# A change to a kernel

A Trainium2 kernel in raw Bass. Each change is traced through the code before it is run; then its result is given, and at the end why.

## The inputs

From the reference program:

~~~python
kernel_name = 'mk_seq_postln_d2_jaxref_r8_d6b08e'
~~~

The reference program's inputs, by name, type and shape:

~~~text
L0_attn_embedding: float32 [4, 1024, 128]
L0_attn_Wq: float32 [128, 128]
L0_attn_bq: float32 [128]
L0_attn_Wk: float32 [128, 128]
L0_attn_bk: float32 [128]
L0_attn_Wv: float32 [128, 128]
L0_attn_bv: float32 [128]
L0_attn_Wo: float32 [128, 128]
L0_attn_bo: float32 [128]
L0_ffn_wqkv: float32 [2, 128, 1536]
L0_ffn_q_scale: float32 [2, 64]
L0_ffn_k_scale: float32 [2, 64]
L0_ffn_wo: float32 [2, 512, 128]
L0_ffn_ln_g: float32 [2, 128]
L0_ffn_ln_b: float32 [2, 128]
L0_ffn_w1: float32 [2, 128, 682]
L0_ffn_b1: float32 [2, 682]
L0_ffn_w2: float32 [2, 341, 128]
L0_ffn_b2: float32 [2, 128]
L1_attn_ln_w: float32 [128]
L1_attn_ln_b: float32 [128]
L1_attn_w_q: float32 [128, 128]
L1_attn_w_kv: float32 [128, 256]
L1_attn_w_o: float32 [128, 128]
L1_attn_theta: float32 []
L1_ffn_w_gate: int32 [384, 128]
L1_ffn_w_up: int32 [384, 128]
L1_ffn_w_down: int32 [128, 384]
~~~

## The kernel

This version passes the check below. Parts that the changes do not touch are left out, as marked.

~~~python
from contextlib import ExitStack
import numpy as np
import concourse.bass as bass
from concourse import mybir
ACT = mybir.ActivationFunctionType
ALU = mybir.AluOpType
AX = mybir.AxisListType
F32 = mybir.dt.float32
BF16 = mybir.dt.bfloat16
I32 = mybir.dt.int32
P = 128
B = 4
S = 1024
D = 128
T = B * S
TILES = T // P
CH = 512
# ... lines 18 to 24 left out
WH = 8
WD = 64
INNER = WH * WD
WINDOW = 64
KEYS = WINDOW + P
PAIRS = WH // 2
HALF = WH // 2
HIDDEN = 341
# ... lines 33 to 41 left out
    def __init__(self, eng, sem, per, i, passed=None):
        self.eng, self.sem, self.per, self.i, self.n, self.passed = eng, sem, per, i, 0, passed
# ... lines 44 to 53 left out
class Scope:
# ... lines 55 to 59 left out
    def ps(self, name, shape, dt=F32):
        return self.ctx.enter_context(self.nc.psum_tensor(f"{self.tag}_{name}", shape, dt))
    def sem(self, name):
        handle = self.nc.alloc_semaphore(name=f"{self.tag}_{name}")
        if not self.handles:
            self.signals.callback(self.clear)
        self.handles.append(handle)
        return handle
# ... lines 68 to 71 left out
    def sems(self, name, n=2):
        return [self.sem(f"{name}{k}") for k in range(n)]
# ... lines 74 to 76 left out
class Landing:
    def __init__(self, s, name, per):
        self.sems, self.count = s.sems(name), 16 * per
    def all(self, eng):
        for sem in self.sems:
            eng.wait_ge(sem, self.count)
class Kept:
    LOADS = 8 + 2 * (5 + 14) + 5 + 3
    def __init__(self, nc, ctx, early):
# ... lines 86 to 91 stand in the diff
        self.gain, self.bias = s.sb("gain", [P, 1]), s.sb("bias", [P, 1])
        self.raw = s.sb("raw", [P, 3, 3 * P], I32)
# ... lines 94 to 101 left out
        self.pos = s.sb("pos", [P, S // P])
# ... lines 103 to 116 left out
        self.mixer_in = {"N": s.sb("N", [P, 2, CT, D]), "HT": s.sb("HT", [P, 2, CH]), "mhalf": s.sb("mhalf", [P, CT]),
                         "stats": s.sb("stats", [P, CT, 6]), "mv": s.sb("mv", [P, 2, 2, CT, 2])}
        self.mixer_in.update({n: s.sb(n, [P, 2, 2, CT]) for n in ("veps", "rstd", "shift")})
# ... lines 120 to 125 left out
        self.local = [{"wqkv": s.sb(f"wqkv{n}", [P, 3 * INNER]), "wo": s.sb(f"lwo{n}", [P, PAIRS, D]),
                       "scales": s.sb(f"scales{n}", [P, 2, WD]), "tab": s.sb(f"tab{n}", [P, 4, S // P, WD])} for n in range(2)]
# ... lines 128 to 133 stand in the diff
        def bring(dst, src):
            eng.dma_start(dst, src).then_inc(self.arrived, 16)
# ... lines 136 to 172 left out
    def prepare_tables(self, pool, layer):
        pool.wait_ge(self.arrived, 16 * self.LOADS)
        nc, half_d, k = self.nc, WD // 2, self.local[layer]
        for z in range(2):
            cos, sin = k["tab"][:, 2 * z, :, :], k["tab"][:, 2 * z + 1, :, :]
            g = k["scales"][:, z, :].rearrange("p (a d) -> p a d", a=1)
            nc.gpsimd.tensor_tensor(cos, cos, g.broadcast_to([P, S // P, WD]), ALU.mult).then_inc(self.ready, 1)
# ... lines 180 to 309 left out
    def take_source(self, act, bank):
        act.wait_ge(self.mix_turned, 1)
        self.nc.scalar.copy(self.mixed[:, :], bank).then_inc(self.mix_taken, 1)
# ... lines 313 to 321 left out
    def prepare_casts(self, pool):
# ... lines 323 to 327 left out
        for e in range(2):
            nc.gpsimd.tensor_copy(self.wswap[:, e:D:2], self.wqkv[:, 1 - e:D:2]).then_inc(self.ready, 1)
# ... lines 330 to 338 left out
        last = nc.vector.bn_stats(stats[:, t, :], x[:, t, :])
# ... lines 340 to 342 left out
        last = nc.vector.bn_aggr(mv[:, t, :], stats[:, t, :])
    st.then_wait(last)
    return nc.vector.tensor_scalar(veps[:, :], mv[:, :, 1], EPS, None, ALU.add)
def phase_l0_project(nc, s, kept, a, x, wq, bq, wk, bk, wv, bv, q_parts, k_parts, v_all, zero_rows, zeros_d, operands):
# ... lines 347 to 350 left out
    with s.ctx:
        ident, bvr = kept.ident, kept.mixer_in["N"][:, 0, 0, :]
        w = {n: s.sb("w" + n, [P, D]) for n in "qkv"}
        bias = {n: s.sb("b" + n, [P, 1]) for n in "qk"}
        bqs = s.sb("bqs", [P, 1])
        X = s.sb("X", [P, 2, CT, D])
        XT = s.sb("XT", [P, 2, CH])
# ... lines 358 to 365 stand in the diff
        cleared = s.sem("cleared")
        first_in, batch_in = s.sem("first_in"), s.sem("batch_in")
        x_in = s.sems("x_in")
        x_turned = s.sem("x_turned")
        xt_ready = s.sem("xt_ready")
        made = {n: s.sem("made" + n) for n in "qkv"}
        taken = {n: s.sem("taken" + n) for n in "qkv"}
        split = {n: s.sem("split" + n) for n in "qk"}
        stored = {n: s.sems("stored" + n) for n in "qk"}
        dve_step = s.sem("dve_step")
        with nc.Block() as block:
# ... lines 377 to 402 left out
            def _(sp):
                xr = x.rearrange("b (c t p) d -> (b c) p t d", t=CT, p=P)
                def load(c):
                    if c > 1:
                        sp.wait_ge(x_turned, c - 1)
                    sp.dma_start(X[:, c % 2], xr[c]).then_inc(x_in[c % 2], 16)
# ... lines 409 to 442 left out
            def _(pe):
                def turn(c):
                    pe.wait_ge(x_in[c % 2], 16 * (c // 2 + 1))
                    if c > 1:
                        pe.wait_ge(xt_ready, c - 1)
                    for t in range(CT):
                        last = nc.tensor.transpose(pT[c % 2][:, t * P:(t + 1) * P], X[:, c % 2, t, :], ident[:, :])
                    last.then_inc(x_turned, 1)
                def project(c):
                    pe.wait_ge(xt_ready, c + 1)
                    for n in "qk":
                        if c > 1:
                            pe.wait_ge(taken[n], c - 1)
                        nc.tensor.matmul(pM[n][c % 2][:, :], w[n][:, :], XT[:, c % 2, :], start=True, stop=True).then_inc(made[n], 1)
                    if c > 1:
                        pe.wait_ge(taken["v"], c - 1)
                    if c == 0:
                        pe.wait_ge(v_in, 16 * 2)
                    for t in range(CT):
                        last = nc.tensor.matmul(pM["v"][c % 2][:, t * P:(t + 1) * P], XT[:, c % 2, t * P:(t + 1) * P], w["v"][:, :],
                                                start=True, stop=True)
                    last.then_inc(made["v"], 1)
# ... lines 465 to 473 left out
            def _(act):
# ... lines 475 to 478 left out
                def take_turned(c):
# ... lines 480 to 482 left out
                    nc.scalar.copy(XT[:, c % 2, :], pT[c % 2][:, :]).then_inc(xt_ready, 1)
# ... lines 484 to 540 left out
class ProjectTail:
    ORDER = list(range(0, T // CH, 2)) + list(range(1, T // CH, 2))
    HALF = len(ORDER) // 2
    BY_DVE = 2
    def __init__(self, nc, s, kept, attn, x_in_d, x_out_d, landing, following, pX, pS):
        self.nc, self.kept, self.attn, self.landing, self.following = nc, kept, attn, landing, following
        rows = lambda x: x.rearrange("b (j t p) d -> b j p t d", t=CT, p=P)
# ... lines 548 to 560 stand in the diff
        for i, c in enumerate(self.ORDER):
            sp.dma_start(self.chunks[:, c], self.x_rows[c // 2, c % 2]).then_inc(self.x_in[i], 16)
    def store(self, sp):
        for i, c in enumerate(self.ORDER):
# ... lines 565 to 571 stand in the diff
        nc = self.nc
        nc.gpsimd.memset(r["mhalf"][:, :], -0.5).then_inc(self.half_set, 1)
        bias = self.kept.bo0[:, :].rearrange("p (t d) -> p t d", t=1).broadcast_to([P, CT, D])
        for i, c in enumerate(self.ORDER):
            pool.wait_ge(self.x_in[i], 16)
            nc.gpsimd.tensor_tensor(self.chunks[:, c], self.chunks[:, c], bias, ALU.add).then_inc(self.biased, 1)
        pool.wait_ge(self.half_set, 1)
        for i in range(len(self.ORDER)):
            j = i % 2
            pool.wait_ge(self.var_ready, i + 1)
            if i > 1:
                pool.wait_ge(self.normed, i - 1)
            nc.gpsimd.tensor_tensor(r["rstd"][:, 0, j], r["veps"][:, 0, j], r["mhalf"][:, :], ALU.pow).then_inc(self.rstd_ready, 1)
    def turn(self, pe, i, pT):
        c = self.ORDER[i]
        if i > 1:
            pe.wait_ge(self.at_ready, i - 1)
        for t in range(CT):
            last = self.nc.tensor.transpose(pT[i % 2][:, t * P:(t + 1) * P], self.attn[:, c * CT + t, :], self.kept.ident[:, :])
# ... lines 591 to 598 stand in the diff
        last.then_inc(self.made, 1)
    def take(self, eng, copy, i, pT):
        eng.wait_ge(self.turned, i + 1)
        if i > 1:
            eng.wait_ge(self.made, i - 1)
        copy(self.AT[:, i % 2, :], pT[i % 2][:, :]).then_inc(self.at_ready, 1)
    def normalise(self, act, i):
        r, j, c = self.room, i % 2, self.ORDER[i]
        act.wait_ge(self.shift_ready, i + 1 - self.BY_DVE)
        for t in range(CT):
            last = self.nc.scalar.activation(self.chunks[:, c, t, :], self.chunks[:, c, t, :], ACT.Identity,
                                             bias=r["shift"][:, 0, j, t:t + 1], scale=r["rstd"][:, 0, j, t:t + 1])
        last.then_inc(self.normed, 1)
    def normalise_by_dve(self, dve, i):
        r, j, c = self.room, i % 2, self.ORDER[i]
        dve.wait_ge(self.rstd_ready, i + 1)
# ... lines 615 to 621 stand in the diff
        dve.wait_ge(self.biased, i + 1)
        self.nc.vector.tensor_tensor(x, self.pY[i].rearrange("p (t d) -> p t d", t=CT), x, ALU.add).then_inc(self.added, 1)
        dve.wait_ge(self.added, i + 1)
        if 1 < i < 2 + self.BY_DVE:
            dve.wait_ge(self.normed, i - 1)
        if i >= 2 + self.BY_DVE:
            dve.wait_ge(self.rstd_ready, i - 1)
            dve.wait_ge(self.shift_ready, i - 1 - self.BY_DVE)
        st = Step(dve, self.stats_step, 2, i, self.stats_passed)
        norm_stats(self.nc, dve, st, r["stats"], r["mv"][:, 0, j], r["veps"][:, 0, j], x).then_inc(self.var_ready, 1)
    def shift(self, dve, i):
        r, j = self.room, i % 2
        dve.wait_ge(self.rstd_ready, i + 1)
        if i >= 2 + self.BY_DVE:
            dve.wait_ge(self.normed, i - 1)
        self.nc.vector.scalar_tensor_tensor(r["shift"][:, 0, j], r["mv"][:, 0, j, :, 0], -1.0, r["rstd"][:, 0, j], ALU.mult, ALU.mult)\
            .then_inc(self.shift_ready, 1)
    def tensor_first(self, pe, g, half, pT):
# ... lines 640 to 642 left out
        if at in turns:
            self.turn(pe, turns[at], pT)
        if at in projects:
# ... lines 646 to 676 stand in the diff
            if 0 < i <= self.BY_DVE:
# ... lines 678 to 690 stand in the diff
    HQ = S // 2
    QT = HQ // P
    ROWS = B * QT
    SLOTS = 4
    RING = 3
# ... lines 696 to 701 left out
    with s.ctx:
        ident = kept.ident
        Q, K, V = operands
        E = [s.sb(f"E{j}", [P, B, HQ]) for j in range(SLOTS)]
# ... lines 706 to 710 left out
        O = s.sb("O", [P, HQ])
        OS = s.sb("OS", [P, HQ])
        inv = s.sb("inv", [P, QT, B])
# ... lines 714 to 722 stand in the diff
        exped = s.sems("exped")
        summed = s.sems("summed", SLOTS)
        crossed = s.sem("crossed")
        topped = s.sem("topped")
        folded = s.sems("folded")
        neg_turned = s.sems("neg_turned")
        neg_high = s.sem("neg_high")
        neg_parted = s.sems("neg_parted")
        constants = s.sem("constants")
        neg_split = s.sems("neg_split")
        neg_stored = s.sems("neg_stored")
# ... lines 734 to 737 left out
        normed = s.sem("normed")
        last_inverted, last_normed = s.sem("last_inverted"), s.sem("last_normed")
        tail = ProjectTail(nc, s, kept, attn, a["L0_attn_embedding"], x_out_d, landing, following, pX, pS)
# ... lines 741 to 752 left out
        class Banks:
            def __init__(self):
                self.at, self.last = 0, ["top"] * RING
            def take(self, kind="top"):
                slot, held = self.at % RING, self.last[-RING]
                back = RING - 1 - sum(k != "top" for k in self.last[len(self.last) - RING:])
                self.at += 1
                self.last.append(kind)
                return slot, held, back
# ... lines 762 to 767 left out
        with nc.Block() as block:
# ... lines 769 to 782 left out
            def _(sp):
# ... lines 784 to 794 left out
                def head(h, j):
                    store_neg(1, h, j)
                    if not (isinstance(h, int) and h + 2 >= H):
                        if not (isinstance(h, int) and h + 2 < R):
                            sp.wait_ge(scored[1], 2 * NT * (h + 2 - R + 1))
                        else:
                            sp.wait_ge(v_ready[h + 2], 1)
# ... lines 802 to 878 left out
            def _(pe):
                banks = Banks()
                turned = [None, None]
# ... lines 882 to 915 left out
                def products(n, g, half):
                    if half == 0:
                        for k in range(2):
                            pe.wait_ge(exped[k], NT * n.n + g + 1)
                        if g == 0:
                            pe.wait_ge(o_ready, n.n)
                            pe.wait_ge(v_ready[n.j], n.round + 1)
# ... lines 923 to 926 left out
                    if half == 1:
                        last.then_inc(summed[g % SLOTS], 1)
# ... lines 929 to 948 left out
                def unit(n, before, after, after2):
                    pe.wait_ge(neg_stored[n.z], NEGS * (n.h + 1))
                    for g in range(NT):
# ... lines 952 to 969 left out
                        if g > CLOSE_AT and not after.exists():
                            if g == CLOSE_AT + 1:
                                pe.wait_ge(topped, TOPS * UNITS)
                                pe.wait_ge(normed, UNITS - 2)
                                pe.wait_ge(last_normed, 1)
                            tail.tensor_first(pe, g, 1, tail.banks(banks.at % RING))
                units(unit)
# ... lines 977 to 990 stand in the diff
                kept.sines(act)
                load(act, 1, 1, K, k_parts, 1)
                def take_sums(n):
                    act.wait_ge(summed[LAST], (NT // SLOTS) * (n.n + 1))
                    act.wait_ge(o_turned, n.n)
                    nc.scalar.copy(O[:, :], pO[:, :]).then_inc(o_ready, 1)
                def take_neg(m):
# ... lines 998 to 1000 left out
                    slot, _, _ = banks.take("neg")
                    nc.scalar.copy(negp[m.z][:, :], pX[slot][0:MAX_ROWS * ROWS, 0:P]).then_inc(neg_split[m.z], 1)
                def take_out(n):
                    act.wait_ge(o_turned, n.n + 1)
                    act.wait_ge(normed, n.n)
                    slot, _, _ = banks.take("out")
                    nc.scalar.copy(OS[:, :], pX[slot][:, :]).then_inc(o_taken, 1)
# ... lines 1008 to 1010 left out
                def unit(n, before, after, after2):
                    for g in range(NT):
                        act.wait_ge(summed[g % SLOTS], (NT // SLOTS) * n.n + g // SLOTS)
                        for k in range(2):
                            act.wait_ge(scored[k], NT * n.n + g + 1)
                            nc.scalar.activation(E[g % SLOTS][:, 2 * k:2 * k + 2, :], pS[k][:, :, :], ACT.Exp).then_inc(exped[k], 1)
# ... lines 1017 to 1024 left out
                for n in range(4):
                    kept.take_rows(act, n, n // 2, n % 2, pS[n // 2][:, n % 2, :])
                kept.take_source(act, pO[:, 0:32])
                pass_tops(TOPS)
                take_neg(Unit(0))
                pass_tops(2 * (AHEAD - ROWS))
                units(unit)
# ... lines 1032 to 1038 stand in the diff
                def top(m, q):
                    if q == 0:
                        dve.wait_ge(folded[m.z], m.h)
                    for k in range(2):
                        slot, _, _ = banks.take()
                        dve.wait_ge(crossed, TOPS * m.n + 2 * q + k + 1)
                        nc.vector.tensor_reduce(top2[m.z][:, ROW_ORDER[q], k:k + 1], pX[slot][:, :], AX.X, ALU.max).then_inc(topped, 1)
# ... lines 1046 to 1069 left out
                def norm_from_bank(n, slot, count):
                    dve.wait_ge(o_turned, n.n + 1)
                    if count:
                        dve.wait_ge(last_normed, count)
# ... lines 1074 to 1078 left out
                    nc.vector.tensor_tensor(out, sums[:, :, :, 0:HD], scale, ALU.mult).then_inc(last_normed, 1)
                units(unit)
                slot = banks.at % RING
                tail.vector_first(dve, tail.banks(slot))
                norm_from_bank(Unit(UNITS - 1), slot, 1)
                tail.vector_rest(dve)
class LocalStart:
    def __init__(self, nc, s, kept, x_pad):
        self.nc, self.kept, self.x_pad = nc, kept, x_pad
# ... lines 1088 to 1094 stand in the diff
                cols = slice(half * D // 2, (half + 1) * D // 2)
                sp.dma_start(self.Hs[:, k, cols], self.x_pad[0, k * P + 1 - half:(k + 1) * P + 1 - half, cols]).then_inc(self.h_in[k], 16)
    def turn(self, pe, bank):
        pe.wait_ge(self.h_in[0], 32)
        self.nc.tensor.transpose(bank[:, 0:P], self.Hs[:, 0, :], self.kept.ident[:, :]).then_inc(self.turned, 1)
    def take(self, act, bank):
        act.wait_ge(self.turned, 1)
        self.nc.scalar.copy(self.HT[:, 0, :], bank[:, 0:P]).then_inc(self.ht_ready, 1)
# ... lines 1103 to 1108 left out
class FfnFeed:
    def __init__(self, nc, room, s, mids, first_rows, weights):
# ... lines 1111 to 1114 left out
        self.h_in, self.x_in = s.sems("h_in_f"), s.sems("x_in_f")
        self.mhalf_set, self.in_step, self.stats_passed = s.sem("mhalf_set_f"), s.sem("in_step"), s.sem("stats_passed")
        self.var_in, self.rstd_in, self.h_normed, self.turned, self.ht_ready = (
            s.sem(n) for n in ("var_in", "rstd_in", "h_normed", "turned_f", "ht_ready_f"))
# ... lines 1119 to 1128 left out
    def load_h(self, sp, n):
        layer, nn = n // self.CHUNKS, n % self.CHUNKS
        if n >= 2:
            sp.wait_ge(self.turned, n - 1)
        for half in range(2):
            cols = slice(half * D // 2, (half + 1) * D // 2)
            sp.dma_start(self.room["H"][:, n % 2, :, cols], self.rows(self.mids[layer][:, 1 - half:1 - half + S, cols], nn))\
                .then_inc(self.h_in[n % 2], 16)
    def load_x(self, sp, n):
        layer, nn = n // self.CHUNKS, n % self.CHUNKS
        for r, x in enumerate(self.residuals(layer)):
            sp.dma_start(self.room[f"X{r}"][:, n % 2], self.rows(x, nn)).then_inc(self.x_in[n % 2], 16)
# ... lines 1141 to 1147 left out
    def begin_stats(self, dve, n):
        dve.wait_ge(self.h_in[n % 2], 32 * (n // 2 + 1))
# ... lines 1150 to 1163 left out
    def normalise(self, dve, n, tiles=slice(0, CT)):
        r, u = self.room, n % 2
        dve.wait_ge(self.rstd_in, n + 1)
        for t in range(tiles.start, tiles.stop):
            last = self.nc.vector.tensor_scalar(r["H"][:, u, t, :], r["H"][:, u, t, :], r["mv"][:, 0, u, t, 0:1], r["rstd"][:, 0, u, t:t + 1],
                                                ALU.subtract, ALU.mult)
        if tiles.stop == CT:
            last.then_inc(self.h_normed, 1)
def phase_layers(nc, tensors, signals, kept, start, arrived, feed, pad, into_mixer, ended):
    NT = S // P
    RING = 4
# ... lines 1175 to 1177 left out
    KT = -(-HIDDEN // P)
# ... lines 1179 to 1183 left out
    Hs, HT, Y = start.Hs, start.HT, start.Y
# ... lines 1185 to 1191 left out
    VA = s.sb("VA", [P, 2, INNER])
    QT = s.sb("QT", [P, PAIRS, P])
    KTT = s.sb("KT", [P, PAIRS, 2, 2, WINDOW])
    nb = s.sb("nb", [P, 2, WH])
    tot, rec = (s.sb(n, [P, WH]) for n in ("tot", "rec"))
    E = s.sb("E", [P, 2, PAIRS, P])
    ET = s.sb("ET", [P, 2, PAIRS, P])
    OT = s.sb("OT", [P, PAIRS, P])
    G = [s.sb(f"G{k}", [P, CH]) for k in range(KT)]
    U = [s.sb(f"U{k}", [P, 2, CH]) for k in range(KT)]
    FY = s.sb("FY", [P, 2, CT, D])
# ... lines 1203 to 1224 stand in the diff
    down_made, down_taken, var_out, rstd_out, shift_out, done = (
        s.sem(n) for n in ("down_made", "down_taken", "var_out", "rstd_out", "shift_out", "done"))
    out_step, out_passed, x_summed = (s.sem(n) for n in ("out_step", "out_passed", "x_summed"))
    x_stored = s.sems("x_stored")
    half_d = WD // 2
    class Tile:
        def __init__(self, k):
            self.k, self.u, self.ring, self.turn = k, k % 2, k % RING, k % 3
            self.layer, self.kk = k // TILES, k % TILES
            self.wqkv, self.wo, self.tab = (kept.local[self.layer % LAYERS][n] for n in ("wqkv", "wo", "tab"))
# ... lines 1235 to 1238 left out
    class Chunk:
# ... lines 1240 to 1244 left out
        def pair(self, k):
# ... lines 1246 to 1258 left out
        before = [(m, j) for m in range(n, -1, -1) for j in range(KT - 1, -1, -1) if (m, j) < (n, k) and CHUNK[m].pair(j) == p]
# ... lines 1260 to 1271 left out
    with nc.Block() as block:
        @block.sync
        def _(sp):
            def rows_of(t):
                return pad["xa"] if t.layer == 0 else pad["l0"]
            def load_h(t):
                reach(sp, turned, t.k - RING + 1)
                b, i = t.row()
                for half in range(2):
                    cols = slice(half * D // 2, (half + 1) * D // 2)
                    sp.dma_start(Hs[:, t.ring, cols], rows_of(t)[b, bass.ds(i * P + 1 - half, P), cols]).then_inc(h_in[t.ring], 16)
            def load_x(t):
                reach(sp, y_ready, t.k - 1)
                b, i = t.row()
                sp.dma_start(X[:, t.u, :], rows_of(t)[b, bass.ds(i * P + 1, P), :]).then_inc(x_in[t.u], 16)
# ... lines 1287 to 1290 left out
            def keep_low(t):
                sp.wait_ge(v_ready, t.k + 1)
                reach(sp, weighed, t.k - 1)
                sp.dma_start(VA[0:WINDOW, t.u, :], V[0:WINDOW, t.u, :]).then_inc(v_low[t.u], 16)
            def keep_high(t):
                if t.k + 1 < ALL:
                    sp.wait_ge(v_ready, t.k + 1)
# ... lines 1298 to 1305 left out
            def store_x(n):
                sp.wait_ge(down_taken, n + 1)
                sp.dma_start(feed.rows(pad["l0"][:, 1:1 + S, :], n), token_rows[:, n]).then_inc(x_stored[n % 2], 16)
# ... lines 1309 to 1349 left out
        def _(pe):
            def turn(t):
                if t.k == 0:
                    return
                pe.wait_ge(h_in[t.ring], 32 * (t.per(RING) + 1))
                reach(pe, ht_ready, t.k)
                if t.kk == 0:
                    n, k = [(m, j) for m in range(CHUNKS) for j in range(KT) if CHUNK[m].pair(j) == 2][-1]
                    pe.wait_ge(hid_ready, KT * n + k + 1)
                    dst = pQK[:, 0, 0:P]
                elif t.kk < 3:
                    if t.layer:
                        pe.wait_ge(feed.ht_ready, CHUNKS * t.layer)
                    dst = pV[:, t.kk * P:(t.kk + 1) * P]
                else:
                    if t.kk == 3:
                        reach(pe, down_taken, CHUNKS * t.layer)
                    reach(pe, y_ready, t.k - 4)
# ... lines 1368 to 1373 stand in the diff
                    last = nc.tensor.matmul(pQK[:, z, :], HT[:, t.turn, :], t.wqkv[:, z * INNER:(z + 1) * INNER], start=True, stop=True)
                last.then_inc(qk_made, 1)
            def v(t):
                reach(pe, v_ready, t.k)
                if t.kk == 0:
                    pe.wait_ge(ht_ready, t.k + 3)
                nc.tensor.matmul(pV[:, :], HT[:, t.turn, :], t.wqkv[:, 2 * INNER:3 * INNER], start=True, stop=True).then_inc(v_made, 1)
# ... lines 1381 to 1414 left out
            def weigh(t):
                for r in range(2):
                    pe.wait_ge(et_ready[r], t.k + 1)
                pe.wait_ge(ht_ready, min(t.k + 5, TILES * (t.layer + 1)))
# ... lines 1419 to 1429 left out
            def project(t):
                pe.wait_ge(ot_ready, t.k + 1)
                for p in range(PAIRS):
                    last = nc.tensor.matmul(pO[:, 0, :], OT[:, p, :], t.wo[:, p, :], start=(p == 0), stop=(p == PAIRS - 1))
                last.then_inc(y_made, 1)
            def feed_turn(n):
# ... lines 1436 to 1439 left out
                if m.nn == 0:
                    pe.wait_ge(spun, 2 * tiles)
                if m.nn == 1:
                    pe.wait_ge(v_ready, tiles)
                for t in range(CT):
                    last = nc.tensor.transpose(m.turned_in()[:, t * P:(t + 1) * P], feed.room["H"][:, m.u, t, :], ident[:, :])
                last.then_inc(feed.turned, 1)
            def up(n, k):
                m, p, before = CHUNK[n], CHUNK[n].pair(k), last_use(n, k)
                tiles = TILES * (m.layer + 1)
                pe.wait_ge(feed.ht_ready, n + 1)
# ... lines 1451 to 1458 left out
                nc.tensor.matmul(banks[p][0][0:rows, :], m.wg[:, k * P:k * P + rows], feed.room["HT"][:, m.u, :], start=True, stop=True)
                nc.tensor.matmul(banks[p][1][0:rows, :], m.wu[:, k * P:k * P + rows], feed.room["HT"][:, m.u, :], start=True, stop=True)\
# ... lines 1461 to 1748 left out
                nc.vector.tensor_scalar(feed.room["HT"][:, m.u, :], m.turned_in(), m.own[:, 2 * KT:2 * KT + 1], m.own[:, 2 * KT + 1:2 * KT + 2],
                                        ALU.mult, ALU.add).then_inc(feed.ht_ready, 1)
# ... lines 1751 to 1853 left out
class IntStart:
    def __init__(self, nc, s, sems, kept, hidden):
        self.nc, self.kept, self.hidden, self.KT = nc, kept, hidden, hidden // P
        self.weights = {"wg": s.sb("wg", [P, hidden]), "wu": s.sb("wu", [P, hidden]), "wd": s.sb("wd", [P, self.KT, D])}
        self.room = {"HT": s.sb("HT", [P, 2, CH])}
        self.rows = kept.token_rows[:, :, :].rearrange("p (c t) d -> p c t d", t=CT)
        self.weights_turned, self.weights_ready, self.turned, self.ht_ready = (
            sems.sem(n) for n in ("weights_turned", "weights_ready", "turned", "ht_ready"))
# ... lines 1862 to 1866 left out
    def take_weights(self, dve, banks):
        w = self.weights
        for z, dst in enumerate((w["wg"][:, :], w["wu"][:, :], w["wd"][:, :, :].rearrange("p t d -> p (t d)"))):
            dve.wait_ge(self.weights_turned, z + 1)
            self.nc.vector.tensor_copy(dst, banks[z][:, 0:self.hidden]).then_inc(self.weights_ready, 1)
    def turn(self, pe, bank, ident, n=0):
        if n > 0:
            pe.wait_ge(self.ht_ready, n)
        for t in range(CT):
            last = self.nc.tensor.transpose(bank[:, t * P:(t + 1) * P], self.rows[:, n, t, :], ident[:, :])
        last.then_inc(self.turned, 1)
    def take(self, dve, bank, n=0):
        dve.wait_ge(self.turned, n + 1)
        self.nc.vector.tensor_copy(self.room["HT"][:, n % 2, :], bank).then_inc(self.ht_ready, 1)
def phase_ffn(nc, s, start, ended, kept, weights, c, gate, hidden, ln, norm_out, by_act, x_out_d=None, arrived=None, landing=None, following=None):
    KT = -(-hidden // P)
    width = [min(P, hidden - k * P) for k in range(KT)]
    CHUNKS = T // CH
    with s.ctx:
# ... lines 1886 to 1888 left out
        HT = start.room["HT"]
        token_rows = kept.token_rows[:, :, :].rearrange("p (c t) d -> p c t d", t=CT)
        G = [s.sb(f"G{k}", [P, CH]) for k in range(KT)]
        U = [s.sb(f"U{k}", [P, 2, CH]) for k in range(KT)]
        Y = s.sb("Y", [P, 2, CT, D])
        halves = s.sb("halves", [P, CT])
# ... lines 1895 to 1904 stand in the diff
            s.sem(n) for n in ("y_made", "y_taken", "var_out", "rstd_out", "shift_out", "done"))
        out_step, out_passed, x_summed, halves_set = (s.sem(n) for n in ("out_step", "out_passed", "x_summed", "halves_set"))
        stored = landing.sems if landing else None
# ... lines 1908 to 1914 left out
        with nc.Block() as block:
# ... lines 1916 to 1946 left out
            def _(pool):
                nc.gpsimd.memset(halves[:, :], -0.5).then_inc(halves_set, 1)
                pool.wait_ge(halves_set, 1)
                def step(n):
# ... lines 1951 to 1957 left out
                    if ln and live(n):
                        pool.wait_ge(start.x_in[u], 16 * len(start.residuals) * (n // 2 + 1))
# ... lines 1960 to 2080 left out
class MixerStart:
    def __init__(self, nc, s, kept):
        self.nc, self.kept, self.room = nc, kept, kept.mixer_in
        self.rows = kept.token_rows[:, :, :].rearrange("p (c t) d -> p c t d", t=CT)
        self.halves_set, self.in_step, self.stats_passed = s.sem("halves_set"), s.sem("in_step"), s.sem("stats_passed")
        self.var_in, self.rstd_in, self.shift_in, self.h_normed, self.turned, self.ht_ready = (
            s.sem(n) for n in ("var_in", "rstd_in", "shift_in", "h_normed", "turned", "ht_ready"))
# ... lines 2088 to 2103 left out
    def shift_by(self, dve, c):
# ... lines 2105 to 2108 left out
        self.nc.vector.scalar_tensor_tensor(r["shift"][:, 0, c % 2], r["mv"][:, 0, c % 2, :, 0], -1.0, r["rstd"][:, 0, c % 2], ALU.mult, ALU.mult)            .then_inc(self.shift_in, 1)
    def norm(self, act, c):
        r, u = self.room, c % 2
        if c > 1:
            act.wait_ge(self.turned, c - 1)
# ... lines 2114 to 2118 left out
    def turn(self, pe, bank, c=0):
        pe.wait_ge(self.h_normed, c + 1)
        if c > 0:
            pe.wait_ge(self.ht_ready, c)
        for t in range(CT):
            last = self.nc.tensor.transpose(bank[:, t * P:(t + 1) * P], self.room["N"][:, c % 2, t, :], self.kept.ident[:, :])
        last.then_inc(self.turned, 1)
    def take(self, act, bank, c=0):
        act.wait_ge(self.turned, c + 1)
        self.nc.scalar.activation(self.room["HT"][:, c % 2, :], bank[:, :], ACT.Identity, bias=self.kept.bias[:, :], scale=self.kept.gain[:, :])            .then_inc(self.ht_ready, 1)
# ... lines 2129 to 2140 left out
def phase_l1_attention(nc, s, kept, start, following, ended):
# ... lines 2142 to 2147 left out
    with s.ctx:
        ident, wqkv, wo = kept.ident, kept.wqkv, kept.wo
        X, room = start.rows, start.room
        HT, mhalf, stats, mv, veps, rstd, shift = (room[n] for n in ("HT", "mhalf", "stats", "mv", "veps", "rstd", "shift"))
# ... lines 2152 to 2159 left out
        OT = s.sb("OT", [P, 2, CH])
        rec = s.sb("rec", [P, 2, CT, PH])
# ... lines 2162 to 2172 stand in the diff
        kv_made, v_taken, k_spun, k_added, fk_ready = (s.sem(n) for n in ("kv_made", "v_taken", "k_spun", "k_added", "fk_ready"))
        z_made, zt_ready, z_turned, zc_ready, z_mixed, z_ready = (
            s.sem(n) for n in ("z_made", "zt_ready", "z_turned", "zc_ready", "z_mixed", "z_ready"))
        o_made, o_turned, rec_ready, a_ready, a_turned, at_ready, y_made, y_taken = (
            s.sem(n) for n in ("o_made", "o_turned", "rec_ready", "a_ready", "a_turned", "at_ready", "y_made", "y_taken"))
        ot_ready = s.sems("ot_ready")
# ... lines 2179 to 2191 left out
        with nc.Block() as block:
# ... lines 2193 to 2240 left out
            def _(pe):
# ... lines 2242 to 2245 left out
                def make_q(m):
                    pe.wait_ge(ht_ready, m.c + 1)
# ... lines 2248 to 2316 left out
                def project(m):
                    pe.wait_ge(at_ready, m.c + 1)
                    for t in range(CT):
                        last = nc.tensor.matmul(pT[:, t * P:(t + 1) * P], AT[:, m.u, t * P:(t + 1) * P], wo[:, :], start=True, stop=True)
                    last.then_inc(y_made, 1)
# ... lines 2322 to 2465 left out
        kept = Kept(nc, ctx, early)
# ... lines 2467 to 2541 left out
~~~

## The check

Each version is built for the chip and then run in the instruction-level simulator with its race detector on. The run must end, and the outputs must be finite and agree with the reference within bounds. A version can fail by a data race, a semaphore race, a deadlock, NaN or inf, wrong values, a read of memory that it has not written, or a refusal by the build. The simulator fills memory that was never written with NaN and refuses most reads of bytes that still belong to an earlier tile. The race detector takes semaphore waits and drains, with what follows from them, as order. Queue order serves between TensorE's matmuls and transposes, except in the row-tile case below; on another engine it does not order a compute instruction's write after an earlier compute instruction's read, whatever the distance. It also counts as data races, when nothing orders them, two engines on one PSUM bank and 32-partition quadrant, reads included; two matmuls from different row tiles of one tiling mode into one bank and quadrant; and two Pool instructions in which different Q7 cores both read or both write the same 16 partitions, the cores being counted from each operand's start partition. A wait on an engine's compute instruction covers its earlier compute instructions. Most reads of SBUF or PSUM bytes last written under another tensor's name are refused, padding included.

## Change 1, to the kernel above

~~~diff
--- before.py
+++ after.py
@@ -86,6 +86,7 @@
         s = Scope(nc, ctx, "kept")
         self.nc = nc
         self.ident_in, self.arrived, self.ready = s.sem("ident_in"), s.sem("arrived"), s.sem("ready")
+        self.psum = [s.ps(f"pair{n}", [P, 2, CH]) for n in range(4)]
         self.ident = s.sb("ident", [P, P])
         self.wqkv = s.sb("wqkv", [P, 3 * D])
         self.wo = s.sb("wo", [P, D])
@@ -128,6 +129,8 @@
         self.ffn = [{"wg": s.sb(f"wg{n}", [P, HIDDEN]), "wu": s.sb(f"wu{n}", [P, HIDDEN]), "wd": s.sb(f"wd{n}", [P, 3, D]),
                      "own": s.sb(f"own{n}", [P, 8]), "b2r": s.sb(f"b2r{n}", [P, D])} for n in range(2)]
         self.rows = s.sb("rows", [P, 2, S // P, H, HD])
+    def banks(self):
+        return [pair[:, z, :] for pair in self.psum for z in range(2)]
     def load_ident(self, eng, a):
         eng.dma_start(self.ident[:, :], a["ident"]).then_inc(self.ident_in, 16)
     def load(self, eng, a, share):
@@ -358,8 +361,9 @@
         F = {n: s.sb("f" + n, [P, 2, CH]) for n in "qk"}
         R = s.sb("R", [P, CH])
         PT = {n: s.sb("pt" + n, [P, 2, 3, CH], BF16) for n in "qk"}
-        pT = [s.ps(f"pT{j}", [P, CH]) for j in range(2)]
-        pM = {n: [s.ps(f"p{n}{j}", [P, CH]) for j in range(2)] for n in "qkv"}
+        banks = kept.banks()
+        pT = banks[0:2]
+        pM = {n: banks[2 + 2 * k:4 + 2 * k] for k, n in enumerate("qkv")}
         qk_in, v_in = s.sem("qk_in"), s.sem("v_in")
         zeroed = s.sem("zeroed")
         bias_scaled = s.sem("bias_scaled")
@@ -548,13 +552,13 @@
         self.x_rows, self.out_rows = rows(x_in_d), rows(x_out_d)
         self.chunks = kept.token_rows[:, :, :].rearrange("p (c t) d -> p c t d", t=CT)
         self.room, self.AT = kept.mixer_in, kept.mixer_in["HT"]
-        self.pX, self.pY = pX, [None] * self.HALF + [pS[y // 2][:, y % 2, :] for y in range(4)]
-        self.x_in = s.sems("x_in", len(self.ORDER))
+        self.pX, self.pY = pX, [None] * (self.HALF - 1) + [pS[y // 2][:, y % 2, :] for y in (0, 1, 2, 3, 0)]
+        self.x_in, self.last_set = s.sems("x_in", len(self.ORDER)), s.sem("last_set")
         (self.half_set, self.turned, self.at_ready, self.made, self.biased, self.added, self.var_ready, self.rstd_ready,
          self.shift_ready, self.normed, self.stats_step, self.stats_passed) = (
             s.sem(n) for n in "half_set turned at_ready made biased added var_ready rstd_ready shift_ready z_normed stats_step stats_passed".split())
     def banks(self, slot):
-        for i in range(self.HALF):
+        for i in range(self.HALF - 1):
             self.pY[i] = self.pX[slot][:, :]
         return [self.pX[(slot + 1) % 3], self.pX[(slot + 2) % 3]]
     def load(self, sp):
@@ -565,7 +569,10 @@
             if i == 2:
                 sp.wait_ge(self.landing.sems[0], 16)
                 self.following.load(sp)
-            sp.wait_ge(self.normed, i + 1)
+            if i + 1 < len(self.ORDER):
+                sp.wait_ge(self.normed, i + 1)
+            else:
+                sp.wait_ge(self.last_set, 1)
             sp.dma_start(self.out_rows[c // 2, c % 2], self.chunks[:, c]).then_inc(self.landing.sems[i % 2], 16)
     def gpsimd(self, pool):
         r = self.room
@@ -591,8 +598,10 @@
         last.then_inc(self.turned, 1)
     def project(self, pe, i):
         pe.wait_ge(self.at_ready, i + 1)
-        if 0 < i < self.HALF:
+        if 0 < i < self.HALF - 1:
             pe.wait_ge(self.added, i)
+        if i == len(self.ORDER) - 1:
+            pe.wait_ge(self.added, self.HALF)
         for t in range(CT):
             last = self.nc.tensor.matmul(self.pY[i][:, t * P:(t + 1) * P], self.AT[:, i % 2, t * P:(t + 1) * P], self.kept.wo0[:, :],
                                          start=True, stop=True)
@@ -615,7 +624,7 @@
         for t in range(CT):
             x = self.chunks[:, c, t, :]
             last = self.nc.vector.tensor_scalar(x, x, r["mv"][:, 0, j, t, 0:1], r["rstd"][:, 0, j, t:t + 1], ALU.subtract, ALU.mult)
-        last.then_inc(self.normed, 1)
+        last.then_inc(self.normed if i < self.BY_DVE else self.last_set, 1)
     def add(self, dve, i):
         r, j, x = self.room, i % 2, self.chunks[:, self.ORDER[i]]
         dve.wait_ge(self.made, i + 1)
@@ -646,31 +655,34 @@
             self.project(pe, projects[at])
     def tensor_rest(self, pe, pT, last_ready, pH):
         n = len(self.ORDER)
+        self.project(pe, self.HALF - 1)
         pe.wait_ge(last_ready, 2)
         for i in range(self.HALF, self.HALF + 2):
             self.turn(pe, i, pT)
         for i in range(self.HALF, n):
+            if i + 1 == n:
+                self.following.turn(pe, pH)
             self.project(pe, i)
             if i + 2 < n:
                 self.turn(pe, i + 2, pT)
-        self.following.turn(pe, pH)
+        pe.wait_ge(self.at_ready, n)
+        self.following.first_products(pe, self.pX[0:2])
     def scalar_rest(self, act, pT, pH):
         n, h, copy = len(self.ORDER), self.HALF, self.nc.scalar.copy
         for i in range(h, h + 2):
             self.take(act, copy, i, pT)
         self.normalise(act, h - 2)
-        self.take(act, copy, h + 2, pT)
+        for i in range(h + 2, n):
+            self.take(act, copy, i, pT)
         self.normalise(act, h - 1)
-        self.take(act, copy, h + 3, pT)
+        self.following.take(act, pH)
         for i in range(h, n - 1):
             self.normalise(act, i)
-        self.following.take(act, pH)
-        self.normalise(act, n - 1)
     def vector_first(self, dve, pT):
         copy = self.nc.vector.tensor_copy
         for i in range(2):
             self.take(dve, copy, i, pT)
-        for i in range(self.HALF):
+        for i in range(self.HALF - 1):
             self.add(dve, i)
             if i + 2 < self.HALF:
                 self.take(dve, copy, i + 2, pT)
@@ -678,13 +690,10 @@
                 self.normalise_by_dve(dve, i - 1)
     def vector_rest(self, dve):
         n = len(self.ORDER)
-        for i in range(self.BY_DVE, self.HALF):
-            self.shift(dve, i)
-        for i in range(self.HALF, n):
+        for i in range(self.HALF - 1, n):
             self.add(dve, i)
-            if i > self.HALF:
-                self.shift(dve, i - 1)
-        self.shift(dve, n - 1)
+            self.shift(dve, i - 1)
+        self.normalise_by_dve(dve, n - 1)
 def phase_l0_heads(nc, s, ended, kept, a, q_parts, k_parts, v_all, attn, operands, x_out_d, landing, following):
     UNITS = 2 * H
     NT = S // P
@@ -714,9 +723,9 @@
         last_inv = s.sb("last_inv", [P, QT, B])
         ones = s.sb("ones", [P, 1])
         minus = s.sb("minus", [P, 1])
-        pS = [s.ps(f"pS{j}", [P, 2, HQ]) for j in range(2)]
-        pX = [s.ps(f"pX{j}", [P, S // 2]) for j in range(RING)]
-        pO = s.ps("pO", [P, HQ])
+        pS = [kept.psum[j][:, :, :] for j in range(2)]
+        pX = kept.banks()[4:4 + RING]
+        pO = kept.banks()[7]
         loaded = s.sems("loaded", R)
         v_ready = s.sems("v_ready", R)
         scored = s.sems("scored")
@@ -977,14 +986,13 @@
                 last = Unit(UNITS - 1)
                 pT = tail.banks(banks.at % RING)
                 products(last, NT - 2, 1)
-                tail.project(pe, tail.HALF - 1)
                 for half in range(2):
                     products(last, NT - 1, half)
-                pe.wait_ge(tail.added, tail.HALF)
+                pe.wait_ge(tail.added, tail.HALF - 1)
                 close(last, TOPS * UNITS)
                 for k in range(2):
                     pe.wait_ge(exped[k], NT * UNITS)
-                tail.tensor_rest(pe, pT, last_normed, pT[0])
+                tail.tensor_rest(pe, pT, last_normed, pO)
             @block.scalar
             def _(act):
                 banks = Banks()
@@ -1032,7 +1040,7 @@
                 banks.take("out")
                 pT = tail.banks(banks.at % RING)
                 take_sums(Unit(UNITS - 1))
-                tail.scalar_rest(act, pT, pT[0])
+                tail.scalar_rest(act, pT, pO)
             @block.vector
             def _(dve):
                 banks = Banks()
@@ -1088,7 +1096,13 @@
         tiles = kept.rows[:, :, :, :, :].rearrange("p z t h d -> p z t (h d)")
         self.Hs, self.HT, self.Y = tiles[:, 0, 0:4, :], tiles[:, 1, 0:3, :], tiles[:, 1, 4:6, :]
         self.h_in = s.sems("h_in", 4)
-        self.turned, self.ht_ready = s.sem("turned"), s.sem("ht_ready")
+        self.turned, self.ht_ready, self.qk_made = s.sem("turned"), s.sem("ht_ready"), s.sem("qk_made")
+    def first_products(self, pe, banks):
+        pe.wait_ge(self.ht_ready, 1)
+        for z in range(2):
+            last = self.nc.tensor.matmul(banks[z][:, :], self.HT[:, 0, :], self.kept.local[0]["wqkv"][:, z * INNER:(z + 1) * INNER],
+                                         start=True, stop=True)
+        last.then_inc(self.qk_made, 1)
     def load(self, sp):
         for k in range(4):
             for half in range(2):
@@ -1203,22 +1217,22 @@
     stats = s.sb("stats", [P, CT, 6])
     mv = s.sb("mv", [P, 2, CT, 2])
     veps, rstd, shift = (s.sb(n, [P, 2, CT]) for n in ("veps", "rstd", "shift"))
-    pS = [s.ps(f"pS{u}", [P, 2, PAIRS, P]) for u in range(2)]
-    pQK = s.ps("pQK", [P, 2, INNER])
-    pV = s.ps("pV", [P, INNER])
-    pO = s.ps("pO", [P, PAIRS, P])
+    pS = [kept.psum[u][:, :, :].rearrange("p z (a c) -> p z a c", a=PAIRS) for u in range(2)]
+    pQK = kept.psum[2][:, :, :]
+    pV = kept.banks()[6]
+    pO = kept.banks()[7].rearrange("p (a c) -> p a c", a=PAIRS)
     banks = [[pS[u][:, z, :, :].rearrange("p a c -> p (a c)") for z in range(2)] for u in range(2)] + [[pQK[:, z, :] for z in range(2)]]
     pY = pO[:, :, :].rearrange("p a c -> p (a c)")
     token_rows = kept.token_rows[:, :, :].rearrange("p (c t) d -> p c t d", t=CT)
     s = signals
     mhalf_set = s.sem("mhalf_set")
     cleared, least_set = s.sem("cleared"), s.sem("least_set")
-    h_in, turned, ht_ready = start.h_in, start.turned, start.ht_ready
+    h_in, turned, ht_ready, qk_made = start.h_in, start.turned, start.ht_ready, start.qk_made
     x_in, stored = s.sems("x_in"), s.sems("stored")
     v_low, v_high = s.sems("v_low"), s.sems("v_high")
-    (qk_made, v_made, v_ready, squared, summed, clamped, inv_ready, spun,
+    (v_made, v_ready, squared, summed, clamped, inv_ready, spun,
      added, rotated, qk_turned, q_ready, k_ready, scored, biased, weighed, ot_ready, y_made, y_ready) = (
-        s.sem(n) for n in "qk_made v_made v_ready squared summed clamped inv_ready spun "
+        s.sem(n) for n in "v_made v_ready squared summed clamped inv_ready spun "
         "added rotated qk_turned q_ready k_ready scored biased weighed ot_ready y_made y_ready".split())
     exped, inverted, scaled, e_turned, et_ready = (s.sems(n) for n in "exped inverted scaled e_turned et_ready".split())
     made, gated, hid_ready = (s.sem(n) for n in ("made", "gated", "hid_ready"))
@@ -1368,6 +1382,8 @@
                     dst = pO[:, 1, :]
                 nc.tensor.transpose(dst, Hs[:, t.ring, :], ident[:, :]).then_inc(turned, 1)
             def qk(t):
+                if t.k == 0:
+                    return
                 pe.wait_ge(ht_ready, t.k + 1)
                 reach(pe, spun, 2 * t.k)
                 for z in range(2):
@@ -1895,10 +1911,8 @@
         stats = s.sb("stats", [P, CT, 6])
         mv = s.sb("mv", [P, 2, CT, 2])
         veps, rstd, shift = (s.sb(n, [P, 2, CT]) for n in ("veps", "rstd", "shift"))
-        pT = s.ps("pT", [P, CH])
-        pG = [s.ps(f"pG{k}", [P, CH]) for k in range(KT)]
-        pU = [s.ps(f"pU{k}", [P, CH]) for k in range(KT)]
-        pY = s.ps("pY", [P, CH])
+        banks = kept.banks()
+        pT, pG, pU, pY = banks[0], banks[1:1 + KT], banks[4:4 + KT], banks[7]
         turned, ht_ready = start.turned, start.ht_ready
         made, gated, hid_ready = (s.sems(n, KT) for n in ("made", "gated", "hid_ready"))
         y_made, y_taken, var_out, rstd_out, shift_out, done = (
@@ -2162,11 +2176,8 @@
         A = s.sb("A", [P, 2, CT, D])
         AT = s.sb("AT", [P, 2, CH])
         Y = s.sb("Y", [P, 2, CT, D])
-        pT = s.ps("pT", [P, CH])
-        pM = [s.ps(f"pM{z}", [P, CH]) for z in range(2)]
-        pK, pV = s.ps("pK", [P, CH]), s.ps("pV", [P, CH])
-        pF = [s.ps(f"pF{z}", [P, CH]) for z in range(2)]
-        pZ = s.ps("pZ", [P, CH])
+        banks = kept.banks()
+        pT, pM, pK, pV, pF, pZ = banks[0], banks[1:3], banks[3], banks[4], banks[5:7], banks[7]
         set_up = s.sem("set_up")
         ht_ready = start.ht_ready
         q_made, q_spun, q_ready, formed, ft_ready = (s.sem(n) for n in ("q_made", "q_spun", "q_ready", "formed", "ft_ready"))
~~~

### Trace

1. Hunks, in order.
- `Kept`: four PSUM tensors `pair{n}` `[P, 2, CH]` fp32; `banks()` lists them as banks 0–7.
- `phase_l0_project`: `pT` = 0,1; `pM` q = 2,3, k = 4,5, v = 6,7.
- `ProjectTail.__init__`, `banks`: new `pY` map, new semaphore `last_set`.
- `store`: the last store waits on `last_set`.
- `project`: changed waits on `added`.
- `normalise_by_dve`: increments `last_set` for i ≥ 2.
- `tensor_rest`, `scalar_rest`, `vector_first`, `vector_rest`: reordered; `first_products` added.
- Heads: `pS` = banks 0–3, `pX` = 4–6, `pO` = 7; `project(3)` moved; `close` follows `added ≥ 3`; `pH` = `pO`.
- `LocalStart`: owns `qk_made`; `first_products`.
- `phase_layers`: `pS` 0–3, `pQK` 4,5, `pV` 6, `pO` 7; `qk(0)` skipped.
- `phase_ffn`, `phase_l1_attention`: banks handed out from `kept.banks()`.

2. Space and shapes. Each pair is 2 × 512 × 4 = 4096 B per partition; four make 16384 B. The Trainium skill, "PSUM — Partial Sum Buffer", gives 8 banks of 2 KiB, so PSUM is filled exactly. Every printed `s.ps` is removed; left-out lines are not visible. `HQ` = `INNER` = `PAIRS*P` = 512 = `CH`. Does `pG` overlap `pU`? The old code held 2 + 2·KT banks, so KT ≤ 3, `pG` ⊂ 1–3, `pU` ⊂ 4–6, `pY` = 7. In `phase_l1_attention` the six names take eight distinct banks.

3. Engine orders with `ORDER` = [0,2,4,6,1,3,5,7], `HALF` = 4, n = 8. `pY` = [slot, slot, slot, bank 0, 1, 2, 3, bank 0].
PE: wait `added ≥ 3`, `close`, wait both `exped`, project 3, wait `last_normed ≥ 2`, turn 4, 5, project 4, turn 6, project 5, turn 7, project 6, `following.turn`, project 7, wait `at_ready ≥ 8`, `first_products`.
ACT: `take_sums`, take 4, 5, normalise 2, take 6, 7, normalise 3, `following.take`, normalise 4, 5, 6.
DVE: takes 0–3, adds 0–2, `normalise_by_dve` 0, 1, `norm_from_bank`, then add 3, shift 2, add 4, shift 3, … add 7, shift 6, `normalise_by_dve(7)`.

4. The `pY` banks. Projects 1 and 2 wait `added ≥ i` before reusing `pX[slot]`. `close` follows `added ≥ 3`, which counts add 2, now the last reader of that bank. Project 3 lost its `added` wait; it writes bank 0, last read by the Exp, and `pe.wait_ge(exped[k], NT * UNITS)` stands before `tensor_rest`. Can project 7 overwrite bank 0 under add 3? `pe.wait_ge(self.added, self.HALF)` needs 4 increments, adds 0–3. Closed. Add 7 waits `made ≥ 8`.

5. `AT` and `pT`. Take 4 writes `AT[:, 0]` after `made ≥ 3` (project 2); take 5 writes `AT[:, 1]` after `made ≥ 4` (project 3); take 7 after `made ≥ 6`. Turn i waits `at_ready ≥ i − 1`. `at_ready` passes from DVE to ACT: take 4 needs `turned ≥ 5`, and turn 4 follows project 3's wait `at_ready ≥ 4`, so the four DVE increments come first.

6. `pO` as `pH`. `following.turn` writes bank 7, last read by ACT in `take_sums`. Project 4 waited `at_ready ≥ 5`, raised by take 4, a later ACT instruction, and a wait on an engine's compute instruction covers its earlier compute instructions. `following.take` reads only `bank[:, 0:P]` after `turned ≥ 1`; nothing else touches bank 7 afterwards in the tail.

7. `first_products` writes banks 4 and 5, two of the three `pX` banks whichever value `slot` has. Readers of `pX[slot]`: add 2 and `norm_from_bank`, covered by `added ≥ 3` and `pe.wait_ge(last_ready, 2)`. Readers of the two `pT` banks: takes 6 and 7, covered by `pe.wait_ge(self.at_ready, n)`. Earlier transposes there are TensorE instructions in queue order. Add 7 may run alongside on bank 0, a different bank. `HT[:, 0, :]` is covered by `ht_ready ≥ 1`. The moving operand is 128 × 512, one bank per matmul. The weights `kept.local[0]["wqkv"]` are now read one block earlier.

8. Hand-over to `phase_layers`. `pQK = kept.psum[2]` is banks 4,5, with z = 0,1 matching `pX[0:2]`, under the same tensor name `pair2`. `qk_made` reaches 1 in the tail, so tile k still brings it to k + 1. `qk(0)` drops `ht_ready ≥ 1` and `spun ≥ 0`; the first moved to `first_products`, and `v(0)` has `ht_ready ≥ 3` of its own. `turn` returns at k = 0, so `pQK[:, 0, 0:P]` is not overwritten before tile 0 reads it; turns 1 and 2 go to `pV`.

9. Statistics slots. Add 3 rewrites `mv[1]` after `normed ≥ 2`. Add i ≥ 4 waits `shift_ready ≥ i − 3`: shift i − 2 is increment number i − 3, so add 4 needs shift 2 (issued just before) and add 7 needs shift 5. `rstd_ready ≥ i − 1` frees `veps[j]`. Pool at i = 7 rewrites `rstd[1]` after `normed ≥ 6`, normalise 5, which follows shift 5. Shift 6 waits `normed ≥ 5`, freeing `shift[0]`. `normalise_by_dve(7)` waits `rstd_ready ≥ 8`, which follows `var_ready ≥ 8` and so add 7. It computes (x − mean)·rstd, equal to the ACT form rstd·x − mean·rstd up to rounding.

10. Counts. `normed`: two from DVE, five from ACT, total 7. Highest waits: store i = 6 at 7, Pool at 6, shift 6 at 5. Can an ACT increment overtake a DVE one? Normalise 2 waits `shift_ready ≥ 1`; shift 2 is later on DVE than both DVE normalisations. Normalise 7 goes to `last_set`, so it cannot stand in for normalise 6 at the wait of 7. `shift_ready` totals 5; normalise 6 needs 5.

11. Cycles. Normalise 2 needs shift 2, add 3, project 3, take 3 on DVE: all earlier. Take 7 needs project 5, which needs only takes. Normalise 4 sits behind `following.take`, which needs `h_in[0] ≥ 32`; SP issues those loads at i = 2, after stores needing `normed ≥ 2` from DVE. Project 7 needs take 7 and add 3, neither behind it. Pool i = 6 needs normalise 4, which needs shift 4, Pool i = 4 and normalise 2. Every chain ends.

12. Weighing. No printed line yields a race, miscount, cycle or illegal operand. Two points stay open: a surviving PSUM allocation in left-out lines with no bank free, and the wait covering the earlier read of the local weights. The riskiest new access is `first_products` writing banks 4 and 5; `pe.wait_ge(self.at_ready, n)` together with `pe.wait_ge(last_ready, 2)` closes it. The version is expected to pass.

Verdict before the run: it passes the check (chance of passing: 80 in 100).

### Result

The version passed the check. It also gave the right result on a Trainium2 chip.

## Why change 1 passed

A near version read memory that it had not written, or went out of bounds:

~~~text
RuntimeError: Attempt to read data for psum tensor w_pQK (id: 17) accessed memory that's potentially conflicting with
  - hd_pX0 (line 61, 
~~~

From that version to this one (the hunks that bear on the fault; 3 others are left out):

~~~diff
--- before.py
+++ after.py
@@ -87,4 +87,5 @@
         self.nc = nc
         self.ident_in, self.arrived, self.ready = s.sem("ident_in"), s.sem("arrived"), s.sem("ready")
+        self.psum = [s.ps(f"pair{n}", [P, 2, CH]) for n in range(4)]
         self.ident = s.sb("ident", [P, P])
         self.wqkv = s.sb("wqkv", [P, 3 * D])
@@ -129,4 +130,6 @@
                      "own": s.sb(f"own{n}", [P, 8]), "b2r": s.sb(f"b2r{n}", [P, D])} for n in range(2)]
         self.rows = s.sb("rows", [P, 2, S // P, H, HD])
+    def banks(self):
+        return [pair[:, z, :] for pair in self.psum for z in range(2)]
     def load_ident(self, eng, a):
         eng.dma_start(self.ident[:, :], a["ident"]).then_inc(self.ident_in, 16)
@@ -720,7 +724,7 @@
         ones = s.sb("ones", [P, 1])
         minus = s.sb("minus", [P, 1])
-        pS = [s.ps(f"pS{j}", [P, 2, HQ]) for j in range(2)]
-        pX = [s.ps(f"pX{j}", [P, S // 2]) for j in range(RING)]
-        pO = s.ps("pO", [P, HQ])
+        pS = [kept.psum[j][:, :, :] for j in range(2)]
+        pX = kept.banks()[4:4 + RING]
+        pO = kept.banks()[7]
         loaded = s.sems("loaded", R)
         v_ready = s.sems("v_ready", R)
@@ -1214,8 +1218,8 @@
     mv = s.sb("mv", [P, 2, CT, 2])
     veps, rstd, shift = (s.sb(n, [P, 2, CT]) for n in ("veps", "rstd", "shift"))
-    pS = [s.ps(f"pS{u}", [P, 2, PAIRS, P]) for u in range(2)]
-    pQK = s.ps("pQK", [P, 2, INNER])
-    pV = s.ps("pV", [P, INNER])
-    pO = s.ps("pO", [P, PAIRS, P])
+    pS = [kept.psum[u][:, :, :].rearrange("p z (a c) -> p z a c", a=PAIRS) for u in range(2)]
+    pQK = kept.psum[2][:, :, :]
+    pV = kept.banks()[6]
+    pO = kept.banks()[7].rearrange("p (a c) -> p a c", a=PAIRS)
     banks = [[pS[u][:, z, :, :].rearrange("p a c -> p (a c)") for z in range(2)] for u in range(2)] + [[pQK[:, z, :] for z in range(2)]]
     pY = pO[:, :, :].rearrange("p a c -> p (a c)")
~~~

The weakest place is the hand-over of tile 0's q and k products. `first_products` writes `self.pX[0:2]` in the heads block, `qk` returns at `t.k == 0`, and `phase_layers` reads the result as `pQK`. The deciding rule comes from the check: most reads of SBUF or PSUM bytes last written under another tensor's name are refused.

`pX = kept.banks()[4:4 + RING]` and `pQK = kept.psum[2][:, :, :]` satisfy it. `banks()` lists two banks per pair, so entries 4 and 5 are `kept.psum[2][:, 0, :]` and `[:, 1, :]`: one tensor, the same bytes, the same z order.

The near version kept `s.ps(f"pX{j}", [P, S // 2])` and `s.ps("pQK", [P, 2, INNER])`. The message names that pair: a read of `w_pQK` conflicting with `hd_pX0`. The reading instruction is not named; it is likely the first reader of tile 0's products, in left-out lines. The kernel before the change had the same two allocations. There `qk` ran for tile 0 and wrote `pQK` under its own name before any read.

The near version on a chip: not run. The message indicates overlapping bytes, so its values there would depend on where the allocator placed both tensors.

The trace in hindsight. Step 8 decided it: `pQK` and `pX[0:2]` are banks 4 and 5 under one tensor name. Step 12 ranked the ordering of `first_products` as the riskiest point, while the near version failed on the tensor name. The wait it credits, `pe.wait_ge(self.at_ready, n)`, repeats `at_ready ≥ 8` from project 7. Left-out lines carried the banks used by `close` and `norm_from_bank` in steps 4 and 7. The pass settles both open doubts: no surviving PSUM allocation blocked the build, and the earlier read of `kept.local[0]["wqkv"]` raised no race.

To carry over. When a change moves a matmul into an earlier phase and leaves its reader in the later one, check that writer and reader address the same PSUM tensor by name, bank and slice order, not two allocations that happen to overlap.
